# A change to a kernel

A Trainium2 kernel in Tile for eight cores. Each change is traced through the code before it is run; then its result is given, and at the end why.

## The inputs

From the reference program:

~~~python
kernel_name = 'mk_conv_preact_d1_conv_nchw64_01a86f'
~~~

The reference program's inputs, by name, type and shape, before any split over the cores:

~~~text
x: bfloat16 [2048, 64, 16, 16]
L0_conv_w_up: bfloat16 [64, 64, 4, 4]
L0_conv_b_up: bfloat16 [64]
L0_conv_w_left: bfloat16 [64, 64, 4, 4]
L0_conv_b_left: bfloat16 [64]
L0_conv_w_right: bfloat16 [64, 64, 4, 4]
L0_conv_b_right: bfloat16 [64]
~~~

## The kernel

This version passes the check below.

~~~python
import numpy as np
import concourse.bass as bass
from concourse import mybir
from concourse.libnrt import PhysicalAddress, logical_to_physical_core_id, get_dma_mask_from_physical
F32 = mybir.dt.float32
BF16 = mybir.dt.bfloat16
ACT = mybir.ActivationFunctionType
OP = mybir.AluOpType
ET = mybir.EngineType
N_ARMS = 128
ROUNDS = [2, 4, 3] + [8] * 16
OWN = 10
SLOTS = 4
STREAMS = 3
PF = 6
PER = sum(ROUNDS)
PER0 = sum(ROUNDS[:OWN])
assert 7 * PER + PER0 == 1024
TAPS = {
    "up": [(0, 0), (0, 1), (1, 1), (2, 1), (2, 2)],
    "left": [(1, 1), (2, 0), (2, 1), (2, 2), (3, 1)],
    "right": [(1, 1), (2, 1), (2, 2), (2, 3), (3, 3)],
}
CONVS = ["up", "left", "right"]
ORG = {"up": (0, 0), "left": (1, 0), "right": (1, 1)}
ADDS = {
    "up": [(2, 0, 3, 2, 1, 6), (3, 0, 2, 2, 1, 6), (1, 1, 2, 6, 3, 3)],
    "left": [(2, 0, 2, 2, 1, 6), (3, 1, 2, 2, 1, 6), (1, 1, 2, 5, 2, 4), (0, 1, 2, 7, 4, 2)],
    "right": [(2, 0, 2, 2, 1, 6), (3, 0, 2, 2, 1, 6), (1, 0, 2, 5, 3, 4), (0, 1, 2, 7, 3, 2), (4, 7, 1, 0, 0, 1)],
}
WRAPS = [
    (6 * 18 + 0, 6 * 18 + 12, 37, 4),
    (6 * 18 + 13, 6 * 18 + 1, 37, 4),
    (7 * 18 + 13, 7 * 18 + 1, 74, 2),
    (1 * 18 + 5, 13 * 18 + 5, 20, 4),
    (1 * 18 + 3, 13 * 18 + 15, 17, 4),
    (14 * 18 + 16, 2 * 18 + 4, 17, 4),
    (14 * 18 + 5, 2 * 18 + 5, 20, 4),
    (4 * 18 + 10, 16 * 18 + 10, 1, 1),
    (14 * 18 + 6, 2 * 18 + 6, 1, 1),
    (4 * 18 + 1, 16 * 18 + 13, 1, 1),
    (14 * 18 + 15, 2 * 18 + 3, 1, 1),
]
def input_shard_spec():
    return {}
def view(ap, off, dims):
    return bass.AP(ap.tensor, ap.offset + off, [ap.ap[0], *dims])
class Arm:
    def __init__(self, arm):
        self.rank = arm.logical % 8
        base = arm.logical - self.rank
        phys = [logical_to_physical_core_id(base + q, arm.node_id_4) for q in range(8)]
        masks = [get_dma_mask_from_physical(phys[q], phys[0]) for q in range(8)]
        root = PhysicalAddress.from_phys(phys[0], node_id=arm.node_id_4)
        self.to_root = dict(pid=root.pnc, routing_id=root.rid, dma_engine_mask=masks[self.rank])
        self.incs = [bin(m).count("1") for m in masks]
def kernel(tc, ins, outs):
    nc = tc.nc
    x, out = ins["x"], outs[0]
    xv = x[:, :, :, :].rearrange("(j b) c h w -> (b c) j (h w)", b=2)
    ov = out[:, :, :, :].rearrange("(j b) c h w -> (b c) j (h w)", b=2)
    import ml_dtypes
    eye = nc.inline_tensor(np.eye(64, dtype=ml_dtypes.bfloat16), name="eye")
    gm = np.kron(np.eye(64), np.ones((2, 2))).astype(np.float32) / 4
    gmat = nc.inline_tensor(gm, name="gmat")
    R = len(ROUNDS)
    offs = [sum(ROUNDS[:k]) for k in range(R)]
    def at(r, k):
        o = (PER0 + (r - 1) * PER if r else 0) + offs[k]
        return slice(o, o + ROUNDS[k])
    with (
        tc.sbuf_pool(name="const", bufs=1) as cp,
        tc.sbuf_pool(name="xp", bufs=1) as xp,
        tc.sbuf_pool(name="recv", bufs=SLOTS) as rp,
        tc.sbuf_pool(name="small", bufs=4) as sp,
        tc.psum_pool(name="ps", bufs=2) as pp,
        tc.psum_pool(name="pst", bufs=1) as pt,
    ):
        scratch = rp.tile([128, 7, 2048], BF16, name="recv")
        wsb = scratch[0:64, :3, :]
        bsb = cp.tile([1, 3, 2, 64], BF16, name="bsb")
        eyesb = cp.tile([64, 64], BF16, name="eyesb")
        gsb = cp.tile([128, 128], F32, name="gsb")
        wl = cp.tile([128, 3, 5, 128], BF16, name="wl")
        ones = cp.tile([1, 512], BF16, name="ones")
        warm = cp.tile([1, 1], F32, name="warm")
        ys = [cp.tile([128, 8, 18, 18], BF16, name=f"y{i}") for i in range(3)]
        xbuf = [xp.tile([128, 8, 256], BF16, name=f"xt{i}") for i in range(7)]
        small = ROUNDS.index(8)
        xts = [cp.tile([128, P, 256], BF16, name=f"xs{P}") for P in ROUNDS[:small]]
        xts += [xbuf[i % 7] for i in range(R - small)]
        nc.scalar.dma_start(out=eyesb[:], in_=eye[:])
        for arm in tc.SwitchCoreId([ET.SP], n=N_ARMS):
            r = arm.logical % 8
            for k in range(OWN):
                nc.sync.dma_start(out=xts[k][:, : ROUNDS[k]], in_=xv[:, at(r, k)])
        for v, n in enumerate(CONVS):
            wd = ins["L0_conv_w_" + n][:, :, :, :].rearrange("o c h w -> o (c h w)")
            nc.scalar.dma_start(
                out=wsb[:, v].rearrange("o (b f) -> o b f", b=2),
                in_=bass.AP(wd.tensor, wd.offset, [wd.ap[0], [0, 2], wd.ap[1]]),
            )
        nc.gpsimd.dma_start(out=gsb[:], in_=gmat[:])
        for v, n in enumerate(CONVS):
            bd = ins["L0_conv_b_" + n][:]
            nc.gpsimd.dma_start(out=bsb[:, v], in_=bass.AP(bd.tensor, bd.offset, [[0, 1], [0, 2], bd.ap[0]]))
        nc.vector.memset(warm[:], 1.0)
        nc.scalar.activation(out=warm[:], in_=warm[:], func=ACT.Sqrt)
        nc.vector.memset(wl[0:64, :, :, 64:128], 0.0)
        nc.vector.memset(wl[64:128, :, :, 0:64], 0.0)
        nc.vector.memset(ones[:], 1.0)
        for i, y in enumerate(ys):
            eng = nc.vector if i == 0 else nc.gpsimd
            eng.memset(view(y[:], 0, [[324, 8], [17 * 18, 2], [1, 18]]), 0.0)
            eng.memset(view(y[:], 0, [[324, 8], [18, 18], [17, 2]]), 0.0)
        def weights():
            for v in range(3):
                wps = pp.tile([128, 5, 64], BF16, name="wps", tag=f"cv{v}")
                for t, (a, b) in enumerate(TAPS[CONVS[v]]):
                    src = view(wsb, v * 2048 + a * 4 + b, [[16, 128]])
                    nc.tensor.transpose(wps[:, t], src, eyesb[:])
                nc.scalar.copy(wl[0:64, v, :, 0:64], wps[0:64])
                nc.vector.tensor_copy(wl[64:128, v, :, 64:128], wps[64:128])
        def stats(k):
            P, xt = ROUNDS[k], xts[k]
            st = sp.tile([128, 8, 6], F32, name="st")
            for j in range(P):
                nc.vector.bn_stats(out=st[:, j], in_=xt[:, j])
            sq = sp.tile([128, 8, 2], F32, name="sq")
            mean2 = view(st[:], 1, [[6, P], [3, 2]])
            m2 = view(st[:], 2, [[6, P], [3, 2]])
            nc.vector.tensor_tensor(out=sq[:, :P], in0=mean2, in1=mean2, op=OP.mult)
            nc.vector.scalar_tensor_tensor(out=m2, in0=m2, scalar=1.0 / 128, in1=sq[:, :P], op0=OP.mult, op1=OP.add)
            sps = pt.tile([128, 8, 2], F32, name="sps")
            nc.tensor.matmul(sps[:, :P], gsb[:], st[:, :P, 1:3], start=True, stop=False)
            nc.tensor.matmul(sps[:, :P], gsb[:], st[:, :P, 4:6], start=False, stop=True)
            mv = sp.tile([128, 2, 8], F32, name="mv")
            nc.vector.tensor_copy(mv[:, :, :P], sps[:, :P].rearrange("p j s -> p s j"))
            var = sp.tile([128, 8], F32, name="var")
            rstd = sp.tile([128, 8], F32, name="rstd")
            nmr = sp.tile([128, 8], F32, name="nmr")
            mean, e2 = mv[:, 0, :P], mv[:, 1, :P]
            nc.vector.scalar_tensor_tensor(out=var[:, :P], in0=mean, scalar=-1.0, in1=mean, op0=OP.mult, op1=OP.mult)
            nc.vector.tensor_tensor(out=var[:, :P], in0=var[:, :P], in1=e2, op=OP.add)
            nc.vector.tensor_scalar(out=var[:, :P], in0=var[:, :P], scalar1=0.0, scalar2=1e-5, op0=OP.max, op1=OP.add)
            nc.scalar.activation(out=var[:, :P], in_=var[:, :P], func=ACT.Sqrt)
            nc.vector.reciprocal(rstd[:, :P], var[:, :P])
            nc.vector.scalar_tensor_tensor(
                out=nmr[:, :P], in0=mean, scalar=-1.0, in1=rstd[:, :P], op0=OP.mult, op1=OP.mult
            )
            return rstd, nmr
        def normalize(k, rstd, nmr):
            P, xt, y = ROUNDS[k], xts[k], ys[k % 3]
            for j in range(P):
                nc.scalar.activation(
                    out=y[:, j, 1:17, 1:17],
                    in_=xt[:, j].rearrange("p (h w) -> p h w", h=16),
                    func=ACT.Identity,
                    bias=nmr[:, j : j + 1],
                    scale=rstd[:, j : j + 1],
                )
            for d, s, step, n in WRAPS:
                nc.scalar.copy(view(y[:], d, [[324, P], [step, n]]), view(y[:], s, [[324, P], [step, n]]))
        def convs(k):
            P, xt, y = ROUNDS[k], xts[k], ys[k % 3]
            for v, n in enumerate(CONVS):
                ps = pp.tile([128, 8, 8, 8], F32, name="cps", tag=f"cv{v}")
                nc.tensor.matmul(
                    ps[:, :P], bsb[:, v].rearrange("a b o -> a (b o)"), ones[:, : P * 64], start=True, stop=False
                )
                for t, (a, b) in enumerate(TAPS[n]):
                    rhs = view(y[:], a * 18 + b, [[324, P], [36, 8], [2, 8]])
                    nc.tensor.matmul(ps[:, :P], wl[:, v, t], rhs, start=False, stop=t == 4)
                r0, c0 = ORG[n]
                for i, j, rows, di, dj, w in ADDS[n]:
                    pin = view(ps[:], i * 8 + j, [[64, P], [di * 8 + dj, rows], [1, w]])
                    xio = view(
                        xt[:], (2 * i + r0) * 16 + 2 * j + c0, [[256, P], [di * 32 + dj * 2, rows], [2, w]]
                    )
                    nc.vector.tensor_tensor(out=xio, in0=xio, in1=pin, op=OP.add)
        def exchange(k):
            P, xt, f = ROUNDS[k], xts[k], k + PF
            recv = rp.tile([128, 7, 2048], BF16, name="recv")
            with tc.collective(
                replica_groups=[list(range(8))],
                shared_outs=[recv[:]],
                sems=1,
                alternate_barrier_sems=True,
                stream=f"s{k % STREAMS}",
            ) as cc:
                for arm in tc.SwitchCoreId([ET.Pool, ET.SP], n=N_ARMS):
                    me = Arm(arm)
                    r = me.rank
                    if r:
                        cc.remote_dma(
                            recv[:, r - 1, : P * 256],
                            xt[:, :P].rearrange("p j f -> p (j f)"),
                            remote_sem=cc.sems[0],
                            **me.to_root,
                        )
                        if OWN <= f < R:
                            nc.sync.dma_start(out=xts[f][:, : ROUNDS[f]], in_=xv[:, at(r, f)])
                    else:
                        cc.wait_entry_barrier(synchronizes=[recv[:]])
                        cc.wait_inc(cc.sems[0], sum(me.incs[1:]), acquire=[recv[:]])
                        if k < OWN and k < 2:
                            nc.sync.dma_start(out=ov[:, at(0, k)], in_=xt[:, :P])
                        for q in range(1, 8):
                            nc.sync.dma_start(
                                out=ov[:, at(q, k)],
                                in_=recv[:, q - 1, : P * 256].rearrange("p (j f) -> p j f", f=256),
                            )
                        if k < OWN and k >= 2:
                            nc.sync.dma_start(out=ov[:, at(0, k)], in_=xt[:, :P])
        with tc.manual_schedule(engines={ET.PE, ET.DVE, ET.Activation}):
            weights()
            normalize(0, *stats(0))
            for k in range(R):
                if k + 1 < R:
                    normalize(k + 1, *stats(k + 1))
                convs(k)
                exchange(k)
~~~

## The check

Each version is built for the chip and then run in the instruction-level simulator with its race detector on. The run must end, and the outputs must be finite and agree with the reference within bounds. A version can fail by a data race, a semaphore race, a deadlock, NaN or inf, wrong values, a read of memory that it has not written, or a refusal by the build. The simulator fills memory that was never written with NaN and refuses most reads of bytes that still belong to an earlier tile. Tile gives a tile its slot at its first write; tiles of one tag take their slots in the order in which the code first writes them, while other ready work may be reordered; a deadlock over slots is found when the kernel is built.

## Change 1, to the kernel above

~~~diff
--- before.py
+++ after.py
@@ -8,11 +8,12 @@
 OP = mybir.AluOpType
 ET = mybir.EngineType
 N_ARMS = 128
-ROUNDS = [2, 4, 3] + [8] * 16
-OWN = 10
+ROUNDS = [2, 4, 5] + [8] * 16
+OWN = 8
 SLOTS = 4
 STREAMS = 3
-PF = 6
+PF = 5
+XBUFS = 6
 PER = sum(ROUNDS)
 PER0 = sum(ROUNDS[:OWN])
 assert 7 * PER + PER0 == 1024
@@ -85,21 +86,21 @@
         ones = cp.tile([1, 512], BF16, name="ones")
         warm = cp.tile([1, 1], F32, name="warm")
         ys = [cp.tile([128, 8, 18, 18], BF16, name=f"y{i}") for i in range(3)]
-        xbuf = [xp.tile([128, 8, 256], BF16, name=f"xt{i}") for i in range(7)]
+        xbuf = [xp.tile([128, 8, 256], BF16, name=f"xt{i}") for i in range(XBUFS)]
         small = ROUNDS.index(8)
         xts = [cp.tile([128, P, 256], BF16, name=f"xs{P}") for P in ROUNDS[:small]]
-        xts += [xbuf[i % 7] for i in range(R - small)]
+        xts += [xbuf[i % XBUFS] for i in range(R - small)]
         nc.scalar.dma_start(out=eyesb[:], in_=eye[:])
-        for arm in tc.SwitchCoreId([ET.SP], n=N_ARMS):
-            r = arm.logical % 8
-            for k in range(OWN):
-                nc.sync.dma_start(out=xts[k][:, : ROUNDS[k]], in_=xv[:, at(r, k)])
         for v, n in enumerate(CONVS):
             wd = ins["L0_conv_w_" + n][:, :, :, :].rearrange("o c h w -> o (c h w)")
             nc.scalar.dma_start(
                 out=wsb[:, v].rearrange("o (b f) -> o b f", b=2),
                 in_=bass.AP(wd.tensor, wd.offset, [wd.ap[0], [0, 2], wd.ap[1]]),
             )
+        for arm in tc.SwitchCoreId([ET.SP], n=N_ARMS):
+            r = arm.logical % 8
+            for k in range(PF if r else OWN):
+                nc.sync.dma_start(out=xts[k][:, : ROUNDS[k]], in_=xv[:, at(r, k)])
         nc.gpsimd.dma_start(out=gsb[:], in_=gmat[:])
         for v, n in enumerate(CONVS):
             bd = ins["L0_conv_b_" + n][:]
@@ -119,7 +120,7 @@
                 for t, (a, b) in enumerate(TAPS[CONVS[v]]):
                     src = view(wsb, v * 2048 + a * 4 + b, [[16, 128]])
                     nc.tensor.transpose(wps[:, t], src, eyesb[:])
-                nc.scalar.copy(wl[0:64, v, :, 0:64], wps[0:64])
+                nc.vector.tensor_copy(wl[0:64, v, :, 0:64], wps[0:64])
                 nc.vector.tensor_copy(wl[64:128, v, :, 64:128], wps[64:128])
         def stats(k):
             P, xt = ROUNDS[k], xts[k]
@@ -131,6 +132,9 @@
             m2 = view(st[:], 2, [[6, P], [3, 2]])
             nc.vector.tensor_tensor(out=sq[:, :P], in0=mean2, in1=mean2, op=OP.mult)
             nc.vector.scalar_tensor_tensor(out=m2, in0=m2, scalar=1.0 / 128, in1=sq[:, :P], op0=OP.mult, op1=OP.add)
+            return st
+        def moments(k, st):
+            P = ROUNDS[k]
             sps = pt.tile([128, 8, 2], F32, name="sps")
             nc.tensor.matmul(sps[:, :P], gsb[:], st[:, :P, 1:3], start=True, stop=False)
             nc.tensor.matmul(sps[:, :P], gsb[:], st[:, :P, 4:6], start=False, stop=True)
@@ -198,7 +202,7 @@
                             remote_sem=cc.sems[0],
                             **me.to_root,
                         )
-                        if OWN <= f < R:
+                        if f < R:
                             nc.sync.dma_start(out=xts[f][:, : ROUNDS[f]], in_=xv[:, at(r, f)])
                     else:
                         cc.wait_entry_barrier(synchronizes=[recv[:]])
@@ -213,10 +217,16 @@
                         if k < OWN and k >= 2:
                             nc.sync.dma_start(out=ov[:, at(0, k)], in_=xt[:, :P])
         with tc.manual_schedule(engines={ET.PE, ET.DVE, ET.Activation}):
+            norm = {0: moments(0, stats(0))}
             weights()
-            normalize(0, *stats(0))
+            normalize(0, *norm[0])
+            norm[1] = moments(1, stats(1))
             for k in range(R):
                 if k + 1 < R:
-                    normalize(k + 1, *stats(k + 1))
+                    normalize(k + 1, *norm[k + 1])
+                if k + 2 < R:
+                    st = stats(k + 2)
                 convs(k)
+                if k + 2 < R:
+                    norm[k + 2] = moments(k + 2, st)
                 exchange(k)
~~~

### Trace

1. The diff, hunk by hunk.
 - Constants: `ROUNDS[2]` goes from 3 to 5, `OWN` from 10 to 8 and `PF` from 6 to 5. `XBUFS = 6` is new.
 - Buffers: `xbuf` has six tiles instead of seven, and `xts` cycles modulo 6. `xs3` becomes `xs5`.
 - Initial loads: the SP switch moves behind the weight loads, and its range becomes `PF if r else OWN`.
 - `weights()`: the first copy out of `wps` moves from `nc.scalar` to `nc.vector`.
 - `stats` is split into `stats` (tags `st`, `sq`) and `moments` (PSUM tag `sps`; tags `mv`, `var`, `rstd`, `nmr`).
 - `exchange`: the prefetch guard `OWN <= f < R` becomes `f < R`.
 - Main loop: stats run two rounds ahead, and `moments(k + 2, st)` follows `convs(k)`.

2. Does the partition of the batch still add up? `PER` is 2+4+5+128 = 139. `PER0` is the first eight rounds, 11 + 5·8 = 51. 7·139 + 51 = 973 + 51 = 1024, so the assert holds. `at(1, 0)` starts at 51, where root's `at(0, 7)` ends (43 to 51). The last rank ends at 51 + 6·139 + 139 = 1024. The slices tile the batch.

3. Shapes and space. `ROUNDS.index(8)` is still 3. The small tiles are `xs2`, `xs4`, `xs5`, with distinct names. `xs5` adds 2·512 = 1024 bytes per partition, and one `xbuf` fewer removes 8·256·2 = 4096. Usage falls. For P = 5 the bias operand is `ones[:, :320]`, inside 512 columns.

4. Non-root load coverage. The first switch loads k = 0..4. `exchange(k)` loads f = k + 5: k = 0 gives 5, k = 3 gives 8, k = 13 gives 18, and k = 14 gives 19, which `f < R` rejects. Every round 0..18 is loaded exactly once, under the name `xts[f]`.

5. Does a prefetch overwrite data still being sent? Round f ≥ 9 uses the buffer of round f − 6 = k − 1. At k = 4, f = 9 and `xts[9]` is `xbuf[0]`, which was `xts[3]`, sent in `exchange(3)`. That load has to wait for the remote DMA's read of `xbuf[0]`. Both accesses are on the same tile, so Tile's access history carries the write-after-read. The distance is one round, as with 6 and 7 before.

6. Does the earlier stats call read before the load can be issued? In trip k, `stats(k + 2)` reads `xts[k + 2]`, whose load is in `exchange(k − 3)`. At k = 3, round 5 comes from `exchange(0)`. At k = 6, round 8 comes from `exchange(3)`. At k = 16, round 18 comes from `exchange(13)`. All of these are written earlier in the code, so this adds no cycle on the non-root ranks.

7. The pipeline of statistics tiles. Before the loop, `norm[0]` and `norm[1]` exist. Trip 0 normalizes round 1, takes stats(2), runs convs(0), then moments(2). Trip 6 normalizes 7, takes stats(8), runs convs(6), then moments(8). Trip 16 takes stats(18). Trip 17 normalizes 18 with `norm[18]`. Trip 18 does neither. Every `norm` key is set before use, and `st` is always the one from the same trip. With `bufs=4`, at most two `rstd`/`nmr` pairs are live. `sps` has one slot; its `mv` copy on DVE precedes the next moments matmul, so the slot frees.

8. PSUM. `pp` has three tags times two buffers, six banks, and `pt` has one, so seven of eight. The two `sps` matmuls form one group: `start=True`, then `start=False`. Moving moments after convs interleaves no group into the same bank. `nc.vector.tensor_copy(wl[0:64, ...], wps[0:64])` reads PSUM as bf16 and writes SBUF; the Trainium skill's PSUM page allows VectorE reads of any dtype at element alignment. The transposes write 64 bf16 elements at unit step, which are whole words.

9. `moments(0, ...)` before `weights()` needs only `gsb`, loaded on the Pool queue, and `xts[0]`. The `wsb` and `eyesb` loads stand earlier too. The changed issue place of the SP switch leaves no reader without a writer here.

10. Root load coverage, the counterpart of step 4. On r = 0 the first switch loads k = 0..7. Rounds 3..7 map to `xbuf[0]`..`xbuf[4]`. In `exchange`, the root branch contains no load into `xts`; the prefetch sits under `if r:`. So who writes `xbuf[5]` on root? Rounds mapping to it are 3 + 5 = 8 and 3 + 11 = 14. `OWN = 8` stops at 7, so no DMA on root reaches it. Before the change, `OWN = 10` covered rounds 3..9, exactly the seven buffers.

11. Does root compute round 8 at all? The main loop is outside any core switch: `stats`, `moments`, `normalize` and `convs` run for all 19 rounds on every core. The loads, sends and stores depend on `r`. In trip k = 6 root therefore runs `nc.vector.bn_stats(out=st[:, j], in_=xt[:, j])` with `xt = xts[8] = xbuf[5]`. The in-place adds into `xt` come only in `convs(8)`, later. No memset touches `xbuf`, and the `xp` tiles are separate, with no tag to share.

12. Would the build catch it? In the code, the non-root arms write `xts[8]` in `exchange(3)`, before `stats(8)`, so the tile has a traced first write and a slot. The gap exists only at run time on rank 0, where the bytes are the simulator's NaN fill.

13. Would it stay harmless? Root's rounds 8 and up are never stored, since both stores need `k < OWN`. If the read were let through, `normalize(8)` would put NaN in `ys[2]`, but round 11 rewrites the interior and wraps from `xbuf[2]`, which holds finite stale data. The final output need not carry NaN. The read itself, however, is of memory never written on that core, which the check counts as a failure.

14. Weighing. No race, semaphore or slot fault turned up in steps 4 to 9. Step 11 is certain on every schedule: rank 0 reads `xbuf[5]` in `stats(8)` with no writer. The forecast is a failure at that `bn_stats`, as a read of unwritten memory.

Verdict before the run: it reads memory that it has not written, or goes out of bounds (chance of passing: 7 in 100).

### Result

The version read memory that it had not written, or went out of bounds.

~~~text
concourse.bass_interp.WorkerFailure: Worker process crashed during simulation: 1 (exit code 1)
Worker 1 raised RuntimeError: Attempt to read data for sbuf tensor xt5_127 (id: 21) accessed memory that's uninitialized
~~~

## Trying a fix

Step 11 names this fault: `xt5` is `xbuf[5]`, first read as `xts[8]`, and rank 0 never loads it. The printed lines do not tie Worker 1 to a rank. Rank 0 needs finite bytes in all `small + XBUFS` = 9 round tiles; `OWN` must stay 8 for the batch sum.

~~~diff
--- before.py
+++ after.py
@@ -100,5 +100,5 @@
         for arm in tc.SwitchCoreId([ET.SP], n=N_ARMS):
             r = arm.logical % 8
-            for k in range(PF if r else OWN):
+            for k in range(PF if r else small + XBUFS):
                 nc.sync.dma_start(out=xts[k][:, : ROUNDS[k]], in_=xv[:, at(r, k)])
         nc.gpsimd.dma_start(out=gsb[:], in_=gmat[:])
~~~

Rank 0 now loads rounds 0 to 8, so each of the six `xbuf` tiles is written before its first statistics. `at(0, 8)` is the slice 51 to 59, inside the batch; its result on rank 0 is never stored, since both stores need `k < OWN`. No space or semaphore count changes. Rounds 9 to 18 reuse finite data there. The remaining risk is a second fault hidden behind the early stop, in the shorter ring or the two-round statistics lead. Chance of passing: 88 in 100.

The patched version passed the check.

The run confirms that the ninth load on rank 0 lets the check pass; a chip was not run. The patch cures the fault, since `xbuf[5]` now has a writer there. It gives up no part of the change, only one extra load whose result rank 0 discards. "`OWN` must stay 8" holds only for the printed `ROUNDS`: with `[2, 3, 5]` and `OWN` = 9 the sum is 7·138 + 58 = 1024.

## Why change 1 failed

The deciding rule is in the code: rank 0 needs finite bytes written to all 3 + `XBUFS` round tiles before the first read of each, because the statistics run for all rounds on every core and the reload stands under `if r:`. The original had 10 = 3 + 7, which kept these lines safe.

By the code only the checker objects: rank 0 stores its own rounds only when `k < OWN`, and takes the other ranks' rounds from `recv`, so garbage in round 8 would reach no output. The ninth load gives those bytes a writer, but it changes no value that is stored.

The trace in hindsight. Step 10 decided it, by counting which buffers rank 0's eight loads reach, together with step 11, which showed that round 8 is computed there regardless; both hold. The failing run bears out step 12: the build accepted the tile, and the stop came in simulation. It also bears out step 13: a read whose result is discarded is still refused. It does not show the rank of worker 1 or which instruction made the read. The patched version passed, so in the simulator no second fault stood behind the first once rank 0 had its ninth load. No step rested on left-out lines.

To carry over. When a change alters the number of rotating buffers or of start-up loads, and only some cores reload, count for each core's branch which buffers get a write before the code common to all cores first reads them, even where that core's result is discarded.
